# A change to a kernel

A Trainium2 kernel in raw Bass. Each change is traced through the code before it is run; then its result is given, and at the end why.

## The inputs

From the reference program:

~~~python
kernel_name = 'mk_perceiver_d1_seqx_r4_85c551'
~~~

The reference program's inputs, by name, type and shape:

~~~text
x: float32 [64, 32, 256]
ctx_1024: float32 [64, 257, 256]
L0_xattn_Wq: float32 [256, 256]
L0_xattn_bq: float32 [256]
L0_xattn_Wk: float32 [256, 256]
L0_xattn_bk: float32 [256]
L0_xattn_Wv: float32 [256, 256]
L0_xattn_bv: float32 [256]
L0_attn_Wq: float32 [256, 256]
L0_attn_bq: float32 [256]
L0_attn_Wk: float32 [256, 256]
L0_attn_bk: float32 [256]
L0_attn_Wv: float32 [256, 256]
L0_attn_bv: float32 [256]
L0_attn_Wo: float32 [256, 256]
L0_attn_bo: float32 [256]
L0_ffn_gate_W: float32 [256, 8]
L0_ffn_W1: float32 [8, 256, 512]
L0_ffn_b1: float32 [8, 512]
L0_ffn_W2: float32 [8, 512, 256]
L0_ffn_b2: float32 [8, 256]
~~~

## The kernel

This version passes the check below. Parts that the changes do not touch are left out, as marked.

~~~python
from contextlib import ExitStack
import numpy as np
import concourse.bass as bass
from concourse import mybir
ALU = mybir.AluOpType
ACT = mybir.ActivationFunctionType
AX = mybir.AxisListType
F32 = mybir.dt.float32
BF16 = mybir.dt.bfloat16
I32 = mybir.dt.int32
U32 = mybir.dt.uint32
P = 128
B, T, D = 64, 32, 256
S = 257
H, DH = 16, 16
E, HID = 8, 512
N = B * T
GB = P // T
G = N // P
# ... lines 20 to 25 left out
LOOK = 12
RING = 4
TABLE = TILES
SLOTS = E * N + TABLE * P
EARLY = LOOK
# ... lines 31 to 86 left out
    def count(self, before=0):
        return self.i * 2 + (self.c + 1 - before)
    def visits(self):
        return self.i + (self.c // 2 + 1)
    def index(self):
        return self.i * 2 + self.c
class Tile:
    def __init__(self, i, c):
        self.i, self.c, self.pair, self.ring, self.slot = i, c, c % 2, c % RING, c % LOOK
    def index(self):
        return self.i * LOOK + self.c
    def count(self, before=0):
        return self.i * LOOK + (self.c + 1 - before)
# ... lines 100 to 103 left out
    def pair_visits(self, before=0):
# ... lines 105 to 128 left out
def group(n):
    return Group(n // 2, n % 2)
def early(n):
    return Tile(0, n)
# ... lines 133 to 143 left out
def perceiver_layer(nc, x, ctx, consts, slots_init, xWq, xbq, xWk, xbk, xWvT, xbv, WqT, bq, WkT, bk, WvT, bv, WoT, bo,
# ... lines 145 to 147 left out
    with ExitStack() as stack:
# ... lines 149 to 236 left out
        earlier = sb("earlier", [P, P], BF16)
# ... lines 238 to 266 left out
        table = sb("table", [1, 2, TABLE], I32)
        w1 = sb("w1", [P, E, DC, HID])
        w2 = sb("w2", [P, E, HID // P, D])
        b1_cols = sb("b1_cols", [P, E, HID // P])
        w1_now = ctx_in[:, 0].rearrange("p b s d -> p (b s d)").rearrange("p (t c n) -> p t c n", t=2, c=DC)
# ... lines 272 to 283 stand in the diff
        w = TOP * GC * D
        choices = [c.rearrange("p (k g d) -> p k g d", k=TOP, g=GC) for c in (
            unused[:, 0:w], unused[:, w:2 * w], k_heads[:].rearrange("p c h n -> p (c h n)"),
            v_heads[:].rearrange("p b c h w -> p (b c h w)")[:, 0:w])]
        turn = [ps("turn0"), ps("turn1")]
        xa = [ps("xa0"), ps("xa1")]
        pair = ps("sa01", (P, 2, 512))
        sa = [pair[:, 0], pair[:, 1], ps("sa2")]
        att = pair[:, :, 0:D].rearrange("p r (h k) -> p r h k", k=T)
# ... lines 293 to 301 left out
        def turn_bank(t):
            return turn[0] if isinstance(t.i, int) and t.index() < EARLY else turn[t.pair]
        def down_bank(t):
            return turn[1] if isinstance(t.i, int) and t.index() < APART else exp_bank[t.pair]
# ... lines 306 to 312 left out
        names = ("stats1 mv1 eps1 rstd1 xn1 xn1T_ps xn1T_ready x_bv_ready qbk0 qkT_ps qkT_ready "
                 "turned ctxT_ready scores smax_ready ebias_ready probs_ready recip1 probsT_ps probsT_ready "
                 "mix_ps mix_ready mixT_ps mixT_ready xv_ps x1_ready "
                 "stats2 mv2 eps2 rstd2 xn2_ready xn2T_ps xn2T_ready x1_bo_ready k_ps q_ps v_ps qT_ready bvo_ps bo_ready last_ps last_ready "
                 "k_heads_ready v_heads_ready att_ps att_max_ready att_sub_ready att_exp_ready "
                 "att_scale_ready attT_ps attT_ready y_ps y_ready yT_ps yT_ready o_ps x2_ready "
                 "stats3 mv3 eps3 rstd3 xn3_ready x3_ready "
                 "xn3T_ps xn3T_ready logits_ps logit_bias_ready gate_exp_ready "
# ... lines 321 to 327 stand in the diff
        scattered = [sem("scattered0"), sem("scattered1")]
        ids_loaded = [sem(f"ids_loaded{n}") for n in range(LOOK)]
        gathered = [sem(f"gathered{n}") for n in range(RING)]
        scattered_out = [sem("scattered_out0"), sem("scattered_out1")]
        choice_loaded = [sem(f"choice_loaded{n}") for n in range(COMBINE)]
# ... lines 333 to 344 left out
        def _(sp):
            sp.dma_start(raw_wq[:], xWq.rearrange("(c p) d -> p c d", p=P)).then_inc(xw_in, 16)
            sp.dma_start(raw_wk[:], xWk.rearrange("(c p) d -> p c d", p=P)).then_inc(xw_in, 16)
            def load_x(g):
                sp.dma_start(x_in[:, g.p], x[bass.ds(g.index() * P, P)]).then_inc(x_loaded[g.p], 16)
            def load_context(g):
                src = ctx[bass.ds(g.index() * GB, GB)]
# ... lines 352 to 354 left out
            def load_last_rows(g):
                src = ctx[bass.ds(g.index() * GB, GB)]
                sp.dma_start(ctx_last[:, g.p], src[:, S - 1:S].broadcast_to([GB, T, D])).then_inc(last_loaded[g.p], 16)
# ... lines 358 to 369 left out
            with nc.allow_non_contiguous_dma(reason="bias columns"):
# ... lines 371 to 377 left out
            sp.dma_start(xbv_rows[:], xbv.unsqueeze(0).broadcast_to([P, D])).then_inc(rows_in, 16)
            sp.dma_start(bo_rows[:], bo.unsqueeze(0).broadcast_to([P, D])).then_inc(rows_in, 16)
# ... lines 380 to 386 left out
            with nc.allow_non_contiguous_dma(reason="bias columns"):
# ... lines 388 to 391 left out
            def load_routing(a):
# ... lines 393 to 398 left out
                if a.index() in (2, 3):
                    with nc.allow_non_contiguous_dma(reason="bias columns"):
                        for m in range(a.index() % 2 * 2, a.index() % 2 * 2 + 2):
                            sp.dma_start(b1_cols[:, :, m], b1[:, m * P:(m + 1) * P].rearrange("e p -> p e")).then_inc(exp_b_in, 16)
            def store(d):
                sp.wait_ge(s["xn3_ready"], d.count())
                sp.dma_start(normed_rows[bass.ds(d.index() * P, P)], xn3[:, d.p]).then_inc(rows_stored[d.p], 16)
            def load_expert(a):
# ... lines 407 to 409 left out
                if a.p == 1:
                    sp.dma_start(b2_rows[:, e].rearrange("p e n -> p (e n)"), b2[e].broadcast_to([P, D])).then_inc(exp_b_in, 16)
            def slot(a, b, d, c, f):
                following = a is not None and not (isinstance(a.i, int) and a.index() + 2 >= G)
# ... lines 414 to 424 left out
            def load_ids(t, first):
                sp.dma_start(ids[:, t.slot], slots[bass.ds(first, P)]).then_inc(ids_loaded[t.slot], 16)
# ... lines 427 to 436 left out
            for n in range(EARLY, TILES):
                done = early(n - LOOK)
                sp.wait_ge(scattered_out[done.pair], done.pair_visits() * 16)
                load_ids(Tile(n // LOOK, n % LOOK), first_slot(early(n)))
            def load_chunk(q):
                wait_scattered(sp, tiles_until(q))
                wait(sp, s["combined"], q + 1 - CHUNKS)
# ... lines 444 to 446 left out
            def store_chunk(q):
                sp.wait_ge(s["combined"], q + 1)
# ... lines 449 to 455 left out
        def _(pool):
# ... lines 457 to 462 left out
            def rstd_of(g, n):
                pool.wait_ge(s[f"mv{n}"], g.count())
                nc.gpsimd.tensor_tensor(var_eps[:, n - 1], mean_var[:, n - 1, 1:2], eps[:], ALU.add).then_inc(s[f"eps{n}"], 1)
                pool.wait_ge(s[f"eps{n}"], g.count())
                nc.gpsimd.tensor_tensor(rstd[:, n - 1], var_eps[:, n - 1], power[:], ALU.pow).then_inc(s[f"rstd{n}"], 1)
            def residual1(g):
                pool.wait_ge(x_loaded[g.p], g.visits() * 16)
                nc.gpsimd.tensor_tensor(x_bv[:, g.p], x_in[:, g.p], xbv_rows[:], ALU.add).then_inc(s["x_bv_ready"], 1)
# ... lines 471 to 483 left out
            def residual2(a):
# ... lines 485 to 487 left out
                nc.gpsimd.tensor_tensor(x1_bo[:, a.p], x1[:, a.p], bo_rows[:], ALU.add).then_inc(s["x1_bo_ready"], 1)
            def residual3(d):
                pool.wait_ge(s["xn3_ready"], d.count())
                nc.gpsimd.tensor_tensor(x3[:, bass.ds(d.index(), 1)], x2[:, d.p].unsqueeze(1), xn3[:, d.p].unsqueeze(1), ALU.add).then_inc(s["x3_ready"], 1)
# ... lines 492 to 513 left out
            def gather(t):
# ... lines 515 to 521 left out
                if isinstance(t.i, int) and RING <= t.index() < EARLY + RING:
                    pool.wait_ge(s["xgT_ps"], t.count(RING))
                wait_apart(pool, ids_loaded[t.slot], t.slot_visits() * 16, pool_passed)
                nc.gpsimd.indirect_dma_start(
                    out=xg[:, t.ring], out_offset=None, in_=rows,
                    in_offset=bass.IndirectOffsetOnAxis(ap=ids[:, t.slot, 0:1], axis=0)).then_inc(gathered[t.ring], 16)
            def gather_after(t):
                pool.wait_ge(s["xgT_ps"], t.count())
                gather(t.ahead(RING))
            def scatter_out(t):
                wait_apart(pool, s["exp_scaled_ready"], t.count(), pool_passed)
                nc.gpsimd.indirect_dma_start(
                    out=choice_rows, out_offset=bass.IndirectOffsetOnAxis(ap=ids[:, t.slot, 2:3], axis=0),
                    in_=exp_scaled[:, t.pair], in_offset=None).then_inc(scattered_out[t.pair], 16)
# ... lines 536 to 549 left out
        def _(act):
            act.wait_ge(fused, 1)
            nc.scalar.activation(wqk[:], xa[0][:].rearrange("p (c d) -> p c d", c=DC), ACT.Copy, scale=SCALE).then_inc(fused_copied, 1)
# ... lines 553 to 555 left out
            def with_bias(dst, bank, bias, ready, done, g):
                act.wait_ge(s[ready], g.count())
                for c in range(DC):
                    last = nc.scalar.activation(dst[:, c], bank[:, c * P:(c + 1) * P], ACT.Identity, bias=bias[:, c:c + 1])
# ... lines 560 to 563 left out
            def turned_last(g):
# ... lines 565 to 568 left out
                nc.scalar.copy(ctxT[:, g.p, :, :, S - 1],
                               last_keysT[:, :, bass.ds(g.index() * GB, GB)].rearrange("p c b -> p b c")).then_inc(s["ctxT_ready"], 1)
            def flat(ap):
                return ap[:].rearrange("p c t -> p (c t)")
            def norm1T(a):
                copy_out(flat(xn1T), xa[0], D, "xn1T_ps", "xn1T_ready", a)
            def norm2T(b):
                copy_out(flat(xn2T), sa[0], D, "xn2T_ps", "xn2T_ready", b)
            def norm3T(c):
                copy_out(flat(xn3T), gp, D, "xn3T_ps", "xn3T_ready", c)
            def queries(a):
                if isinstance(a.i, int) and a.index() == 0:
                    act.wait_ge(bias_copied, 3)
                with_bias(qkT, xa[1], bqk, "qkT_ps", "qkT_ready", a)
# ... lines 583 to 597 left out
            def cross_exp(a):
                act.wait_ge(s["ebias_ready"], a.count())
                nc.scalar.activation(probs[:], xa[0][:, 0:S], ACT.Exp, bias=ebias[:],
                                     accum_out=ssum[:, 0:1]).then_inc(s["probs_ready"], 1)
            def cross_probsT(a):
                copy_out(flat(probsT), xa[1], D, "probsT_ps", "probsT_ready", a)
            def cross_mixT(a):
                copy_out(flat(mixT), xa[0], D, "mixT_ps", "mixT_ready", a)
            def gates_exp(c):
                act.wait_ge(s["logit_bias_ready"], c.count())
                nc.scalar.activation(gate_exp[:], gp[:, 3 * P:3 * P + E], ACT.Exp, bias=logit_bias[:],
# ... lines 609 to 624 left out
            def slot(a, b, d, c, f):
                if b is None:
                    run((cross_exp, a), (queries, f), (turned0, f), (cross_probsT, a), (turned1, f), (turned_last, f), (cross_mixT, a),
                        (turned2, f), (turned3, f))
                    return
                own = None if isinstance(a.i, int) and a.index() == 1 else a
                run((norm1T, own), (self_weightsT, d), (norm3T, c), (queries, own), (turned0, f), (norm2T, b), (cross_exp, a), (gates_exp, c),
                    (cross_probsT, a), (turned1, f), (self_yT, d), (cross_mixT, a), (turned_last, f), (turned2, f), (turned3, f),
# ... lines 633 to 642 stand in the diff
                    current_w1(after)
                    expert_xT(after)
            def current_w1(t):
                if isinstance(t.i, int) and t.index() == 0:
                    act.wait_ge(w1_in, E * 16)
                    act.wait_ge(s["table_ready"], 1)
                if isinstance(t.i, int) and t.index() == EARLY:
                    act.wait_ge(s["table_ready"], 3)
                e = act.value_load(table[0:1, 0, bass.ds(t.index(), 1)], min_val=0, max_val=E - 1)
                wait(act, s["hid_ps"], t.count(2))
                nc.scalar.copy(w1_now[:, t.pair].unsqueeze(1), w1[:, bass.ds(e, 1)]).then_inc(s["w1_ready"], 1)
            def expert_xT(t):
                if isinstance(t.i, int) and 2 <= t.index() <= EARLY + 1:
                    act.wait_ge(s["hid_ps"], t.count(2))
                act.wait_ge(s["xgT_ps"], t.count())
                nc.scalar.copy(xgT[:, t.pair], turn_bank(t)[:, 0:D].rearrange("p (c t) -> p c t", c=DC)).then_inc(s["xgT_ready"], 1)
            run((norm3T, group(12)), (self_weightsT, group(13)), (norm1T, group(15)), (queries, group(15)), (norm2T, group(14)),
                (gates_exp, group(12)), (cross_exp, group(15)), (cross_probsT, group(15)), (self_yT, group(13)), (cross_mixT, group(15)),
                (current_w1, early(0)), (current_w1, early(1)), (self_exp, group(14)), (expert_xT, early(0)), (expert_xT, early(1)),
                (values, group(14)), (norm2T, group(15)), (self_weightsT, group(14)), (norm3T, group(13)), (expert_xT, early(2)),
# ... lines 663 to 670 stand in the diff
                (current_w1, early(13)), (expert_xT, early(12)), (relu, early(10)), (relu, early(11)), (expert_xT, early(13)))
            tiles(act, step)
            wait_scattered(act, TILES)
            act.wait_ge(s["combined"], COMBINE - CHUNKS)
            load_choice(act, 1, COMBINE - 1)
        @block.vector
        def _(dve):
# ... lines 678 to 690 left out
            def bias_score(g):
                dve.wait_ge(s["xn1"], g.count())
                nc.vector.tensor_tensor_reduce(out=xn1_bk[:], in0=xn1[:, g.p], in1=wqbk_rows[:], scale=1.0, scalar=0.0,
                                               op0=ALU.mult, op1=ALU.add, accum_out=qbk[:, g.p, 0:1]).then_inc(s["qbk0"], 1)
            def bias_score_end(g):
                dve.wait_ge(s["qbk0"], g.count())
                nc.vector.tensor_tensor(qbk[:, g.p, 1:2], qbk[:, g.p, 0:1], bqbk[:], ALU.add)
# ... lines 698 to 711 left out
            def constant_tables(a):
# ... lines 713 to 715 left out
                nc.vector.tensor_copy(v_heads[:, :, :, :, DH].rearrange("p b c h -> p (b c) h"),
                                      vhead_mask.unsqueeze(1).broadcast_to([P, GB * H // HQ, HQ])).then_inc(s["tables_set"], 1)
                nc.vector.tensor_copy(k_ropes[:], k_rope.unsqueeze(2).broadcast_to([P, HQ, GB, T])).then_inc(s["tables_set"], 1)
                dve.wait_ge(s["tables_set"], 3)
            def gate_sum_of(c):
                dve.wait_ge(s["gate_exp_ready"], c.count())
                nc.vector.reciprocal(gate_sum[:, 1:2], gate_sum[:, 0:1]).then_inc(s["gate_recip"], 1)
            def gates_of(c):
                dve.wait_ge(s["gate_recip"], c.count())
                nc.vector.tensor_scalar(gates[:], gate_exp[:], gate_sum[:, 1:2], None, ALU.mult).then_inc(s["gates_ready"], 1)
            def largest_gates(c):
                wait_apart(dve, s["gates_ready"], c.count(), dve_passed)
                nc.vector.max(top_gates[:], gates[:]).then_inc(s["top_gates_ready"], 1)
            def largest_experts(c):
                wait_apart(dve, s["top_gates_ready"], c.count(), dve_passed)
                nc.vector.max_index(top_experts[:], top_gates[:], gates[:]).then_inc(s["top_index"], 1)
                nc.vector.tensor_scalar(top_sum[:, 0:1], top_gates[:, 0:1], top_gates[:, 1:2], 1e-8, ALU.add, ALU.add).then_inc(s["top_sum_ready"], 1)
            def weights_sum(c):
# ... lines 734 to 737 left out
            def chosen_rows(c):
# ... lines 739 to 742 left out
            def routed_rows(c):
                dve.wait_ge(s["chosen_ready"], c.count() * TOP)
                nc.vector.tensor_tensor(routed[:], chosen[:, 0], chosen[:, 1], ALU.add).then_inc(s["routed_ready"], 1)
            def slot_rows(c):
# ... lines 747 to 749 left out
                nc.vector.tensor_copy(slot_row[:, c.p, :, 0:3:2].unsqueeze(1), tokens[:, bass.ds(c.index(), 1)]).then_inc(s["row_ready"], 1)
            def routed_sum(c):
                dve.wait_ge(s["routed_ready"], c.count())
                nc.vector.tensor_tensor(routed_before[:, 1 - c.p], routed_before[:, c.p], routed[:], ALU.add).then_inc(s["routed_sum"], 1)
            def gate_places(c):
# ... lines 755 to 758 left out
                if isinstance(c.i, int) and c.index() == EARLY_GROUPS - 1:
                    nc.vector.tensor_scalar(counts[:], gp[0:1, 3 * P + 2 * E:3 * P + 3 * E], 1.0 - P, None, ALU.add).then_inc(s["table_step"], 1)
                nc.vector.tensor_tensor(places[:], gp[:, 3 * P + E:3 * P + 2 * E], cst[:, C_FIRST:C_FIRST + E], ALU.add).then_inc(s["places_ready"], 1)
            def own_places(c):
# ... lines 763 to 765 left out
                for k in range(TOP):
                    nc.vector.tensor_tensor_reduce(out=own_place[:, k], in0=chosen[:, k], in1=places[:], scale=1.0, scalar=0.0,
                                                   op0=ALU.mult, op1=ALU.add, accum_out=place[:, k:k + 1]).then_inc(s["place_ready"], 1)
            def own_slots(c):
                dve.wait_ge(s["place_ready"], c.count() * TOP)
                nc.vector.tensor_copy(place_slot[:, c.p], place[:]).then_inc(s["place_slot_ready"], 1)
            def queries_of(b):
# ... lines 773 to 781 left out
                if isinstance(b.i, int) and b.index() == 0:
                    dve.wait_ge(s["bvo_ps"], 1)
                    dve.wait_ge(rows_in, 48)
                    nc.vector.tensor_tensor(bo_rows[:], gp[:, 0:D], bo_rows[:], ALU.add).then_inc(s["bo_ready"], 1)
            def keys_of(b, k):
                dve.wait_ge(s["k_ps"], b.count())
                nc.vector.scalar_tensor_tensor(
                    out=k_heads[:, k], in0=sa[0][:, D + k * P:D + (k + 1) * P].unsqueeze(1).broadcast_to([P, HQ, P]),
                    scalar=b_cols[:, 1, k:k + 1], in1=k_ropes[:].rearrange("p h b t -> p h (b t)"),
                    op0=ALU.add, op1=ALU.mult).then_inc(s["k_heads_ready"], 1)
            def cross_largest(a):
                dve.wait_ge(s["scores"], a.count())
                nc.vector.tensor_reduce(smax[:], xa[0][:, 0:S], AX.X, ALU.max, negate=True).then_inc(s["smax_ready"], 1)
            def cross_bias(a):
                dve.wait_ge(s["smax_ready"], a.count())
                nc.vector.tensor_scalar(ebias[:], smax[:], qbk[:, a.p, 1:2], qbk[:, a.p, 1:2], ALU.subtract, ALU.add).then_inc(s["ebias_ready"], 1)
# ... lines 798 to 800 left out
            def less_largest(b):
# ... lines 802 to 805 left out
            def logits_largest(c):
# ... lines 807 to 811 left out
            def cross_mix(a):
                dve.wait_ge(last_loaded[a.p], a.visits() * 16)
                dve.wait_ge(s["mix_ps"], a.count())
                nc.vector.scalar_tensor_tensor(out=mix[:], in0=ctx_last[:, a.p], scalar=probs[:, S - 1:S],
                                               in1=xa[0][:, 0:D], op0=ALU.mult, op1=ALU.add).then_inc(s["mix_ready"], 1)
            def cross_end(a):
# ... lines 818 to 820 left out
                nc.vector.scalar_tensor_tensor(out=x1[:, a.p], in0=xa[1][:, 0:D], scalar=ssum[:, 1:2], in1=x_bv[:, a.p],
                                               op0=ALU.mult, op1=ALU.add).then_inc(s["x1_ready"], 1)
# ... lines 823 to 829 left out
            def self_scaled(d):
                heads = sa[2][:, 0:H * (DH + 1)].rearrange("p (h w) -> p h w", w=DH + 1)
                dve.wait_ge(s["att_scale_ready"], d.count())
                nc.vector.tensor_tensor(as_heads(y[:], H, DH), heads[:, :, 0:DH],
                                        att_scale[:].unsqueeze(2).broadcast_to([P, H, DH]), ALU.mult).then_inc(s["y_ready"], 1)
            def self_end(d):
# ... lines 836 to 839 left out
                nc.vector.tensor_tensor(x2[:, d.p], sa[2][:, 0:D], x1_bo[:, d.p], ALU.add).then_inc(s["x2_ready"], 1)
            def norm3(d):
# ... lines 842 to 845 left out
            def normed3(d):
# ... lines 847 to 849 left out
            def keys_first(b):
# ... lines 851 to 857 left out
            def mean3(d):
# ... lines 859 to 872 left out
            def tiles_of_experts(done):
# ... lines 874 to 878 left out
                nc.vector.tensor_reduce(tile_count[:], started[:], AX.X, ALU.add).then_inc(s["table_step"], 1)
# ... lines 880 to 882 left out
                nc.vector.tensor_scalar(row_skip[:], tile_count[:], -float(P), float(N), ALU.mult, ALU.add).then_inc(s["table_step"], 1)
                dve.wait_ge(s["table_step"], done + 4)
                nc.vector.tensor_reduce(tile_end[:], up_to[:], AX.X, ALU.add).then_inc(s["table_step"], 1)
                dve.wait_ge(s["table_step"], done + 6)
                return done + 6
            def tiles_passed(done):
                n = EARLY
                nc.vector.tensor_tensor(passed[:, 0:n, 0:E], tile_number[:, 0:n].unsqueeze(2).broadcast_to([1, n, E]),
                                        tile_end[:].unsqueeze(1).broadcast_to([1, n, E]), ALU.is_ge).then_inc(s["table_step"], 1)
                dve.wait_ge(s["table_step"], done + 1)
                nc.vector.tensor_tensor(passed_rows[:, 0:n, 0:E], passed[:, 0:n, 0:E], row_skip[:].unsqueeze(1).broadcast_to([1, n, E]),
                                        ALU.mult).then_inc(s["table_step"], 1)
                nc.vector.tensor_reduce(tile_expert[:, 0:n], passed[:, 0:n, 0:E], AX.X, ALU.add).then_inc(s["table_step"], 1)
                dve.wait_ge(s["table_step"], done + 2)
                nc.vector.tensor_reduce(tile_row[:, 0:n], passed_rows[:, 0:n, 0:E], AX.X, ALU.add).then_inc(s["table_step"], 1)
                dve.wait_ge(s["table_step"], done + 4)
                return done + 4
            def early_table():
                done = tiles_passed(tiles_of_experts(1))
                nc.vector.tensor_scalar(table[:, 0, 0:EARLY], tile_expert[:, 0:EARLY], float(E - 1), None, ALU.min)
                nc.vector.scalar_tensor_tensor(out=table[:, 1, 0:EARLY], in0=tile_number[:, 0:EARLY], scalar=float(P), in1=tile_row[:, 0:EARLY],
                                               op0=ALU.mult, op1=ALU.add).then_inc(s["table_ready"], 1)
                nc.vector.tensor_scalar(early_count[:], tile_end[:], float(EARLY), None, ALU.min).then_inc(s["table_step"], 1)
# ... lines 906 to 908 left out
                nc.vector.tensor_scalar(tile_start[:], tile_number, early_count[:, 0:1], float(P), ALU.add, ALU.mult).then_inc(s["table_step"], 1)
            EARLY_STEPS = 14
            def late_stages():
# ... lines 912 to 914 left out
                nc.vector.tensor_tensor(begun[:], so_far[:].unsqueeze(2).broadcast_to([1, STAGES, N // P]),
                                        cst[0:1, C_FULL:C_FULL + N // P].unsqueeze(1).broadcast_to([1, STAGES, N // P]),
                                        ALU.is_gt).then_inc(s["table_step"], 1)
                dve.wait_ge(s["table_step"], done + 3)
                nc.vector.tensor_reduce(until[:, E:E + STAGES], begun[:], AX.X, ALU.add).then_inc(s["table_step"], 1)
# ... lines 920 to 922 left out
                nc.vector.tensor_tensor(stage_up_to[:], stage_tiles[:].rearrange("p (s e) -> p s e", e=E).unsqueeze(2).broadcast_to([1, len(CUTS), E, E]),
                                        cst[0:1, C_UP_TO:C_UP_TO + E * E].rearrange("p (a b) -> p a b", a=E).unsqueeze(1).broadcast_to([1, len(CUTS), E, E]),
                                        ALU.mult).then_inc(s["table_step"], 1)
                dve.wait_ge(s["table_step"], done + 6)
                nc.vector.tensor_reduce(stage_end[:].rearrange("p (s e) -> p s e", e=E), stage_up_to[:], AX.X, ALU.add).then_inc(s["table_step"], 1)
                dve.wait_ge(s["table_step"], done + 7)
                for n in range(E, STAGES, E):
                    nc.vector.tensor_scalar(stage_end[:, n:n + E], stage_end[:, n:n + E], stage_end[:, n - 1:n], None, ALU.add).then_inc(s["table_step"], 1)
                    dve.wait_ge(s["table_step"], done + 7 + n // E)
                nc.vector.tensor_tensor(stage_gap[:], until[:, E:E + STAGES], stage_end[:], ALU.subtract).then_inc(s["table_step"], 1)
                nc.vector.tensor_scalar(stage_start[:, STAGES:STAGES + 1], stage_end[:, STAGES - 1:STAGES], -float(P), float(E * N), ALU.mult, ALU.add).then_inc(s["table_step"], 1)
                dve.wait_ge(s["table_step"], done + 10)
                nc.vector.scalar_tensor_tensor(out=stage_start[:, 0:STAGES].rearrange("p (s e) -> p s e", e=E),
                                               in0=stage_gap[:].rearrange("p (s e) -> p s e", e=E), scalar=float(P),
                                               in1=first.unsqueeze(1).broadcast_to([1, len(CUTS), E]), op0=ALU.mult, op1=ALU.add).then_inc(s["table_step"], 1)
# ... lines 938 to 940 left out
            def late_table():
# ... lines 942 to 944 left out
                nc.vector.tensor_tensor(passed[:], tile_number.unsqueeze(2).broadcast_to([1, LATE, STAGES]),
                                        stage_end[:].unsqueeze(1).broadcast_to([1, LATE, STAGES]), ALU.is_ge).then_inc(s["table_step"], 1)
                dve.wait_ge(s["table_step"], done + 1)
                nc.vector.tensor_tensor(passed_rows[:], passed[:], stage_skip[:].unsqueeze(1).broadcast_to([1, LATE, STAGES]),
                                        ALU.mult).then_inc(s["table_step"], 1)
                dve.wait_ge(s["table_step"], done + 2)
                nc.vector.tensor_reduce(tile_row[:], passed_rows[:], AX.X, ALU.add).then_inc(s["table_step"], 1)
                dve.wait_ge(s["table_step"], done + 3)
                nc.vector.tensor_tensor(table[:, 1, EARLY:TABLE], tile_start[:], tile_row[:], ALU.add).then_inc(s["table_ready"], 1)
                nc.vector.tensor_tensor(late_row[:], tile_start[:], tile_row[:], ALU.add).then_inc(s["table_step"], 1)
                dve.wait_ge(s["table_step"], done + 4)
                nc.vector.tensor_tensor(past[:], late_row[:].unsqueeze(2).broadcast_to([1, LATE, E - 1]),
                                        first[:, 1:E].unsqueeze(1).broadcast_to([1, LATE, E - 1]), ALU.is_ge).then_inc(s["table_step"], 1)
                dve.wait_ge(s["table_step"], done + 5)
                nc.vector.tensor_reduce(tile_expert[:], past[:], AX.X, ALU.add).then_inc(s["table_step"], 1)
                dve.wait_ge(s["table_step"], done + 6)
# ... lines 961 to 979 stand in the diff
                        combine(q)
            def combine(q):
                if q == 0:
                    dve.wait_ge(s["x3_ready"], G)
                part = slice(q * GC, (q + 1) * GC)
                both = choices[q % CHUNKS]
                dve.wait_ge(choice_loaded[q], 16 * TOP)
                nc.vector.tensor_tensor(both[:, 0], both[:, 0], both[:, 1], ALU.add).then_inc(s["first_added"], 1)
                dve.wait_ge(s["first_added"], q + 1)
                nc.vector.tensor_tensor(x3[:, part], x3[:, part], both[:, 0], ALU.add).then_inc(s["combined"], 1)
            def expert_out(t):
                e = expert_of(t)
                dve.wait_ge(s["exp_ps"], t.count())
                nc.vector.tensor_tensor(exp_out[:, t.pair].unsqueeze(1), down_bank(t)[:, 0:D].unsqueeze(1), b2_rows[:, bass.ds(e, 1)], ALU.add).then_inc(s["exp_out_ready"], 1)
                dve.wait_ge(s["exp_out_ready"], t.count())
                wait(dve, scattered_out[t.pair], t.pair_visits(1) * 16)
                nc.vector.tensor_scalar(exp_scaled[:, t.pair], exp_out[:, t.pair], ids[:, t.slot, 1:2].bitcast(F32), None, ALU.mult).then_inc(s["exp_scaled_ready"], 1)
# ... lines 997 to 999 left out
            def last_stages(g):
                late_stages()
            def last_table(g):
                late_table()
                dve.wait_ge(s["table_ready"], 3)
            run((first_table, group(15)), (logits_largest, group(12)), (cross_largest, group(15)), (cross_bias, group(15)),
                (keys_second, group(14)), (self_sums, group(13)), (gate_sum_of, group(12)), (self_scaled, group(13)), (gates_of, group(12)),
                (queries_of, group(14)), (keys_first, group(14)), (cross_mix, group(15)), (largest_gates, group(12)), (cross_sum, group(15)),
# ... lines 1008 to 1032 stand in the diff
            mm = nc.tensor.matmul
            def transposes(bank, src, n=DC):
                for c in range(n):
                    last = nc.tensor.transpose(bank[:, c * P:(c + 1) * P], src[:, c * P:(c + 1) * P], ident)
                return last
            def keep_busy(n):
# ... lines 1039 to 1043 left out
            for m in range(DC):
                for k in range(DC):
                    last = mm(xa[0][:, m * D:(m + 1) * D], raw_wq[:, k, m * P:(m + 1) * P], raw_wk[:, k], start=(k == 0), stop=(k == DC - 1))
# ... lines 1047 to 1059 left out
            for k in range(DC):
                bk_all = raw_b[:, 1, k:k + 1].broadcast_to([P, P])
                mm(gp[:, 0:D], bk_all, raw_wq[:, k], start=(k == 0), stop=(k == DC - 1))
            for k in range(DC):
                bk_all = raw_b[:, 1, k:k + 1].broadcast_to([P, P])
# ... lines 1065 to 1077 left out
            def norm1T(a):
                pe.wait_ge(s["xn1"], a.count())
                transposes(xa[0], xn1[:, a.p]).then_inc(s["xn1T_ps"], 1)
            def queries(a):
# ... lines 1082 to 1084 left out
                project(xa[1], 0, wqk, xn1T).then_inc(s["qkT_ps"], 1)
# ... lines 1086 to 1101 left out
            def norm3T(c):
# ... lines 1103 to 1140 left out
            def ranks(c):
                wait(pe, s["routed_sum"], c.count(1))
# ... lines 1143 to 1161 left out
            def cross_probsT(a):
# ... lines 1163 to 1165 left out
                transposes(xa[1], probs[:], SK).then_inc(s["probsT_ps"], 1)
# ... lines 1167 to 1174 left out
            def cross_mixT(a):
                pe.wait_ge(s["mix_ready"], a.count())
                transposes(xa[0], mix[:]).then_inc(s["mixT_ps"], 1)
            def cross_out(a):
# ... lines 1179 to 1181 left out
                for k in range(DC):
                    last = mm(xa[1][:, 0:D], mixT[:, k], w_xv[:, k], start=(k == 0), stop=(k == DC - 1))
                last.then_inc(s["xv_ps"], 1)
            def self_scores(b):
# ... lines 1186 to 1189 left out
                for r in range(2):
                    mm(sa[r][:, 0:D], query_rows[:], causal_low[:].unsqueeze(1).broadcast_to([P, H // 2, T]), start=True, stop=False)
# ... lines 1192 to 1228 left out
            def slot(a, b, d, c, f):
                if b is None:
# ... lines 1231 to 1234 left out
                run((norm1T, own), (self_weightsT, d), (norm3T, c), (queries, own), (self_mix, d), (turn0, f), (cross_scores, a), (norm2T, b),
# ... lines 1236 to 1238 left out
            def expert_of(t):
                return pe.value_load(table[0:1, 0, bass.ds(t.index(), 1)], min_val=0, max_val=E - 1)
            def turn_rows(t):
                if isinstance(t.i, int) and 0 < t.index() <= EARLY:
                    pe.wait_ge(s["xgT_ready"], t.index())
                if isinstance(t.i, int) and t.index() == EARLY + 1:
                    pe.wait_ge(s["exp_out_ready"], APART)
                pe.wait_ge(gathered[t.ring], t.ring_visits() * 16)
                transposes(turn_bank(t), xg[:, t.ring]).then_inc(s["xgT_ps"], 1)
            def up_half(t, half):
                for m in range(half * 2, half * 2 + 2):
                    for k in range(DC):
                        last = mm(xa[t.pair][:, m * P:(m + 1) * P], w1_now[:, t.pair, k, m * P:(m + 1) * P], xgT[:, t.pair, k],
                                  start=(k == 0), stop=(k == DC - 1))
                return last
            def up_first(t):
# ... lines 1255 to 1261 stand in the diff
            def up_rest(t):
                up_half(t, 1).then_inc(s["hid_ps"], 1)
            def up(t):
                pe.wait_ge(s["w1_ready"], t.count())
                pe.wait_ge(s["xgT_ready"], t.count())
                up_half(t, 0)
                up_rest(t)
            def down_half(t, half):
                e = expert_of(t)
                for k in range(half * 2, half * 2 + 2):
                    last = mm(down_bank(t)[:, 0:D].unsqueeze(1), hid_relu[:, t.pair, k], w2[:, bass.ds(e, 1), k], start=(k == 0), stop=(k == HID // P - 1))
                return last
            def down_first(t):
# ... lines 1275 to 1277 left out
                elif t.index() < APART:
                    pe.wait_ge(s["exp_out_ready"], t.count(1))
# ... lines 1280 to 1282 left out
                elif t.index() >= APART + 2:
                    pe.wait_ge(s["exp_out_ready"], t.count(2))
                pe.wait_ge(s["hid_ready"], t.count())
                down_half(t, 0)
            def down_rest(t):
                down_half(t, 1).then_inc(s["exp_ps"], 1)
            def step(t, following, after, ahead):
                if following is not None:
                    up(following)
                if after is not None:
                    turn_rows(after)
                e = expert_of(t)
                pe.wait_ge(s["hid_ready"], t.count())
                for k in range(HID // P):
                    last = mm(down_bank(t)[:, 0:D].unsqueeze(1), hid_relu[:, t.pair, k], w2[:, bass.ds(e, 1), k], start=(k == 0), stop=(k == HID // P - 1))
                last.then_inc(s["exp_ps"], 1)
            run((norm1T, group(15)), (norm3T, group(12)), (self_weightsT, group(13)), (queries, group(15)), (self_mix, group(13)),
                (norm2T, group(14)), (cross_scores, group(15)), (logits_rows, group(12)), (self_keys, group(14)), (self_queries, group(14)),
                (cross_probsT, group(15)), (self_yT, group(13)), (cross_mix, group(15)), (self_scores, group(14)), (cross_mixT, group(15)),
                (self_out, group(13)), (cross_out, group(15)), (self_values, group(14)), (turn_rows, early(0)), (self_weightsT, group(14)),
                (ranks, group(12)), (up_first, early(0)), (turn_rows, early(1)), (up_rest, early(0)), (norm2T, group(15)),
                (up_first, early(1)), (turn_rows, early(2)), (up_rest, early(1)), (norm3T, group(13)), (self_keys, group(15)),
# ... lines 1305 to 1308 left out
                (turn_rows, early(5)), (norm3T, group(14)), (up_rest, early(4)), (logits_rows, group(14)), (self_mix, group(15)),
                (turn_rows, early(6)), (down_first, early(2)), (up_first, early(5)), (self_yT, group(15)), (down_rest, early(2)),
                (self_out, group(15)), (up_rest, early(5)), (down_first, early(3)), (up_first, early(6)), (ranks, group(14)),
                (down_rest, early(3)), (turn_rows, early(7)), (norm3T, group(15)), (up_rest, early(6)), (logits_rows, group(15)),
# ... lines 1313 to 1344 left out
~~~

## The check

Each version is built for the chip and then run in the instruction-level simulator with its race detector on. The run must end, and the outputs must be finite and agree with the reference within bounds. A version can fail by a data race, a semaphore race, a deadlock, NaN or inf, wrong values, a read of memory that it has not written, or a refusal by the build. The simulator fills memory that was never written with NaN and refuses most reads of bytes that still belong to an earlier tile.

## Change 1, to the kernel above

~~~diff
--- before.py
+++ after.py
@@ -272,12 +272,11 @@
         b2_rows = sb("b2_rows", [P, E, D])
         ids = sb("ids", [P, LOOK, 3], I32)
         reused = ctxT[:].rearrange("p g b c s -> p (g b c s)")
-        widths = (RING * D, 2 * D, 2 * D, 2 * HID, 2 * HID)
-        xg, xgT, exp_out, hid, hid_relu = (reused[:, sum(widths[:n]):sum(widths[:n + 1])] for n in range(len(widths)))
+        widths = (RING * D, 2 * D, 2 * D, 2 * HID)
+        xg, xgT, exp_out, hid_relu = (reused[:, sum(widths[:n]):sum(widths[:n + 1])] for n in range(len(widths)))
         xg = xg.rearrange("p (t d) -> p t d", t=RING)
         xgT = xgT.rearrange("p (t c n) -> p t c n", t=2, c=DC)
         exp_out = exp_out.rearrange("p (t d) -> p t d", t=2)
-        hid = hid.rearrange("p (t c n) -> p t c n", t=2, c=HID // P)
         hid_relu = hid_relu.rearrange("p (t c n) -> p t c n", t=2, c=HID // P)
         exp_scaled = sb("exp_scaled", [P, 2, D])
         unused = ctx_in[:, 1].rearrange("p b s d -> p (b s d)")
@@ -321,7 +320,7 @@
                  "gate_recip gates_ready top_gates_ready top_index top_expert_ready chosen_ready routed_ready tables_set "
                  "routed_sum rank_ps places_ready place_ready place_slot_ready top_sum_ready top_recip row_ready "
                  "table_step table_ready "
-                 "xgT_ps xgT_ready w1_ready hid_ps hid_biased hid_ready exp_ps exp_out_ready exp_scaled_ready first_added combined")
+                 "xgT_ps xgT_ready w1_ready hid_ps hid_ready exp_ps exp_out_ready exp_scaled_ready first_added combined")
         rows_stored = [sem("rows_stored0"), sem("rows_stored1")]
         spare_ready, gate_in, w1_in, w2_in, exp_b_in, tri_ready = (
             sem(n) for n in ("spare_ready", "gate_in", "w1_in", "w2_in", "exp_b_in", "tri_ready"))
@@ -633,10 +632,16 @@
                     (self_exp, b), (values, b))
             pipeline(act, slot)
             def relu(t):
+                if isinstance(t.i, int) and t.index() == 0:
+                    act.wait_ge(exp_b_in, (E + HID // P) * 16)
+                e = act.value_load(table[0:1, 0, bass.ds(t.index(), 1)], min_val=0, max_val=E - 1)
                 if isinstance(t.i, int) and 2 <= t.index() < EARLY:
                     act.wait_ge(s["exp_ps"], t.count(2))
-                act.wait_ge(s["hid_biased"], t.count())
-                nc.scalar.activation(hid_relu[:, t.pair], hid[:, t.pair], ACT.Relu).then_inc(s["hid_ready"], 1)
+                act.wait_ge(s["hid_ps"], t.count())
+                for m in range(HID // P):
+                    last = nc.scalar.activation(hid_relu[:, t.pair, m], xa[t.pair][:, m * P:(m + 1) * P], ACT.Relu,
+                                                bias=b1_cols[:, bass.ds(e, 1), m])
+                last.then_inc(s["hid_ready"], 1)
             def step(t, following, after, ahead):
                 relu(t)
                 if after is not None:
@@ -663,8 +668,8 @@
                 (relu, early(0)), (current_w1, early(2)), (gates_exp, group(13)), (self_yT, group(14)), (expert_xT, early(3)),
                 (relu, early(1)), (current_w1, early(3)), (current_w1, early(4)), (self_exp, group(15)), (values, group(15)),
                 (self_weightsT, group(15)), (expert_xT, early(4)), (relu, early(2)), (norm3T, group(14)), (expert_xT, early(5)),
-                (current_w1, early(5)), (gates_exp, group(14)), (expert_xT, early(6)), (current_w1, early(6)), (self_yT, group(15)),
-                (relu, early(3)), (relu, early(4)), (current_w1, early(7)), (expert_xT, early(7)), (norm3T, group(15)),
+                (current_w1, early(5)), (gates_exp, group(14)), (expert_xT, early(6)), (relu, early(3)), (current_w1, early(6)), (self_yT, group(15)),
+                (relu, early(4)), (current_w1, early(7)), (expert_xT, early(7)), (norm3T, group(15)),
                 (gates_exp, group(15)), (relu, early(5)), (current_w1, early(8)), (expert_xT, early(8)), (expert_xT, early(9)),
                 (relu, early(6)), (current_w1, early(9)), (expert_xT, early(10)), (relu, early(7)), (current_w1, early(10)),
                 (expert_xT, early(11)), (current_w1, early(11)), (relu, early(8)), (current_w1, early(12)), (relu, early(9)),
@@ -961,19 +966,8 @@
                 nc.vector.tensor_copy(table[:, 0, EARLY:TABLE], tile_expert[:]).then_inc(s["table_ready"], 1)
             def expert_of(t):
                 return dve.value_load(table[0:1, 0, bass.ds(t.index(), 1)], min_val=0, max_val=E - 1)
-            def hidden(t):
-                if isinstance(t.i, int) and t.index() == 0:
-                    dve.wait_ge(exp_b_in, (E + HID // P) * 16)
-                e = expert_of(t)
-                if isinstance(t.i, int) and 2 <= t.index() <= EARLY:
-                    dve.wait_ge(s["hid_ready"], t.count(2))
-                dve.wait_ge(s["hid_ps"], t.count())
-                nc.vector.tensor_tensor(hid[:, t.pair].unsqueeze(1), xa[t.pair][:].rearrange("p (e c n) -> p e c n", e=1, c=HID // P),
-                                        b1_cols[:, bass.ds(e, 1)].unsqueeze(3).broadcast_to([P, 1, HID // P, P]), ALU.add).then_inc(s["hid_biased"], 1)
             sums = {33: (0,), 34: (1,), 35: (2, 3), 36: (4,), 37: (5,), 38: (6, 7)}
             def step(t, following, after, ahead):
-                if following is not None:
-                    hidden(following)
                 expert_out(t)
                 if isinstance(t.i, int):
                     for q in sums.get(t.index(), ()):
@@ -1008,25 +1002,22 @@
                 (largest_experts, group(12)), (self_largest, group(14)), (less_largest, group(14)), (weights_sum, group(12)),
                 (cross_end, group(15)), (self_end, group(13)), (chosen_rows, group(12)), (norm2, group(15)), (routed_rows, group(12)),
                 (mean2, group(15)), (slot_rows, group(12)), (routed_sum, group(12)), (norm3, group(13)), (normed2, group(15)),
-                (mean3, group(13)), (gate_places, group(12)), (normed3, group(13)), (hidden, early(0)), (keys_first, group(15)),
+                (mean3, group(13)), (gate_places, group(12)), (normed3, group(13)), (keys_first, group(15)),
                 (logits_largest, group(13)), (keys_second, group(15)), (self_sums, group(14)), (gate_sum_of, group(13)),
                 (own_places, group(12)), (own_slots, group(12)), (queries_of, group(15)), (self_scaled, group(14)), (gates_of, group(13)),
-                (expert_out, early(0)), (largest_gates, group(13)), (hidden, early(1)), (self_largest, group(15)), (self_end, group(14)),
-                (less_largest, group(15)), (largest_experts, group(13)), (norm3, group(14)), (mean3, group(14)), (hidden, early(2)),
-                (weights_sum, group(13)), (normed3, group(14)), (chosen_rows, group(13)), (routed_rows, group(13)), (gate_places, group(13)),
-                (hidden, early(3)), (expert_out, early(1)), (logits_largest, group(14)), (own_places, group(13)), (self_sums, group(15)),
-                (slot_rows, group(13)), (gate_sum_of, group(14)), (self_scaled, group(15)), (hidden, early(4)), (gates_of, group(14)),
+                (expert_out, early(0)), (largest_gates, group(13)), (self_largest, group(15)), (self_end, group(14)),
+                (less_largest, group(15)), (largest_experts, group(13)), (norm3, group(14)), (mean3, group(14)),                 (weights_sum, group(13)), (normed3, group(14)), (chosen_rows, group(13)), (routed_rows, group(13)), (gate_places, group(13)),
+                (expert_out, early(1)), (logits_largest, group(14)), (own_places, group(13)), (self_sums, group(15)),
+                (slot_rows, group(13)), (gate_sum_of, group(14)), (self_scaled, group(15)), (gates_of, group(14)),
                 (routed_sum, group(13)), (largest_gates, group(14)), (largest_experts, group(14)), (weights_sum, group(14)),
                 (expert_out, early(2)), (own_slots, group(13)), (self_end, group(15)), (norm3, group(15)), (chosen_rows, group(14)),
-                (mean3, group(15)), (slot_rows, group(14)), (routed_rows, group(14)), (hidden, early(5)), (normed3, group(15)),
+                (mean3, group(15)), (slot_rows, group(14)), (routed_rows, group(14)), (normed3, group(15)),
                 (gate_places, group(14)), (routed_sum, group(14)), (expert_out, early(3)), (own_places, group(14)),
-                (logits_largest, group(15)), (hidden, early(6)), (gate_sum_of, group(15)), (gates_of, group(15)), (own_slots, group(14)),
+                (logits_largest, group(15)), (gate_sum_of, group(15)), (gates_of, group(15)), (own_slots, group(14)),
                 (largest_gates, group(15)), (largest_experts, group(15)), (weights_sum, group(15)), (chosen_rows, group(15)),
                 (slot_rows, group(15)), (routed_rows, group(15)), (expert_out, early(4)), (gate_places, group(15)), (own_places, group(15)),
-                (own_slots, group(15)), (hidden, early(7)), (last_stages, group(15)), (expert_out, early(5)), (last_table, group(15)), (hidden, early(8)),
-                (hidden, early(9)), (expert_out, early(6)), (hidden, early(10)), (routed_sum, group(15)), (expert_out, early(7)),
-                (hidden, early(11)), (expert_out, early(8)), (expert_out, early(9)), (expert_out, early(10)), (hidden, early(12)),
-                (expert_out, early(11)))
+                (own_slots, group(15)), (last_stages, group(15)), (expert_out, early(5)), (last_table, group(15)),                 (expert_out, early(6)), (routed_sum, group(15)), (expert_out, early(7)),
+                (expert_out, early(8)), (expert_out, early(9)), (expert_out, early(10)),                 (expert_out, early(11)))
             tiles(dve, step)
         @block.tensor
         def _(pe):
@@ -1255,7 +1246,7 @@
                 if t.index() < 2:
                     pe.wait_ge(s["mixT_ready"] if t.index() == 0 else s["x1_ready"], G)
                 else:
-                    pe.wait_ge(s["hid_biased"], t.count(2))
+                    pe.wait_ge(s["hid_ready"], t.count(2))
                 pe.wait_ge(s["w1_ready"], t.count())
                 pe.wait_ge(s["xgT_ready"], t.count())
                 up_half(t, 0)
~~~

### Trace

1. The hunks, in order.
- 272: `hid` leaves the `ctxT` carve. `hid_relu` moves down by 2*HID elements, and the total use shrinks.
- 321: semaphore `hid_biased` goes.
- 633: ACT `relu` gains the `exp_b_in` wait and a `value_load` of the table. It then waits on `hid_ps` and issues four activations from PSUM `xa[t.pair]` with `bias=b1_cols[:, bass.ds(e, 1), m]`.
- 663: ACT order, `(relu, early(3))` moves ahead of `current_w1(6)` and `self_yT(15)`.
- 961 and 1008: DVE `hidden` and all its calls go.
- 1255: PE `up_first` waits on `hid_ready` instead of `hid_biased`.

2. Arithmetic. Formerly relu took xa + b1 from `hid`, with b1 broadcast along n for each chunk c. Now chunk m uses columns `m*P:(m+1)*P` and a [P, 1] bias. An ACTIVATE computes func(scale*in + bias), so the value is the same Relu(x + b1). The four outputs `hid_relu[:, t.pair, m]`, m = 0..3, each [P, 128], cover the block that down reads as `hid_relu[:, t.pair, k]`. Values agree.

3. Operand legality. The Trainium skill (ScalarE: Activation LUTs) allows a bias as a `[128,1]` per-partition pointer, and ScalarE reads PSUM. `b1_cols` is fp32 by the default of `sb`, as far as its printed call shows. The output lies in the `ctxT` carve, in SBUF. The new element is a register-held offset inside a bias pointer. The printed code uses such offsets for main operands: `w1[:, bass.ds(e, 1)]` on ACT, `b2_rows[:, bass.ds(e, 1)]` on DVE. No printed line uses one in a scalar pointer, and the skill states no rule for it. This remains a residual doubt, with no printed fact against it.

4. Who writes `b1_cols` and the table before relu? Relu(0) waits `exp_b_in` for (8 + 4)*16 = 192, which covers four b1 loads and eight b2 loads. `current_w1(early(0))` stands earlier on ACT and waits `table_ready` 1, covering entries 0..11. `current_w1(early(12))` waits `table_ready` 3 before relu(12) in the loop. Both reads are ordered.

5. Waits removed from DVE. `hidden(0)` held the only DVE wait on `exp_b_in`, and `expert_out` reads `b2_rows`. Is that read still ordered? `expert_out(0)` waits `exp_ps` 1. PE raised it after `hid_ready` 1, which ACT raised after its 192. The chain holds. The DVE table reads follow `first_table`, written on DVE itself; the lines that close it are partly left out, but `expert_out(0)` had `expert_of` before as well. Its `exp_ps` wait can only be met after ACT saw `table_ready`. However, a `value_load` issued before that wait needs its own order: `e = expert_of(t)` is the first line of `expert_out`. `first_table` is first in the DVE list, and its body is left out. Formerly `hidden(0)` did its `expert_of` with only the `exp_b_in` wait ahead of it, which does not cover the table. So the table order came from elsewhere, and remains there.

6. `xa` reuse by up. `up_first(5)` needs `hid_ready >= 5 + 1 - 2 = 4`, so relu(3) has read `xa[1]`. The increment sits on the fourth activation; the skill gives ScalarE's queue as strict FIFO, and the kernel's `with_bias` counts in the same manner. In the loop, `up(t+1)` has no such wait. PE step(t-1) waited `hid_ready` for t-1, which frees the bank of equal parity. For t = 12: `up(13)` needs relu(11), and `down(11)` waited for it before the loop. Covered.

7. `hid_relu` reuse. Early tiles 2..11 keep the `exp_ps` wait. For t >= 12 the old order came partly through DVE: `hidden(t)` followed `expert_out(t-2)`. Does a race open? `hid_ps(13)` is raised by `up(13)` in PE step(12), after `down(11)`. The TensorE page of the Trainium skill states that MATMULs start and end in program order, so `hid_ps(13)` implies that `down(11)` has read `hid_relu[1]`. Middle trip t = 20: `up(20)` in step(19) follows `down(18)` of step(18). Last tile: the same. Only relu(12) against `down(10)` depends on the left-out tail of the PE list. There `up_first(12)` waits for relu(10); the order against `down(10)` is not printed.

8. PSUM banks: ACT now reads `xa` where DVE did. The writers are PE `up` before (`hid_ps`) and PE after (`hid_ready`). `expert_out` and `expert_xT` use other banks. At the handover from groups, `up_first(0)` and `(1)` keep `mixT_ready` and `x1_ready`. No collision appears.

9. Deadlock: ACT order now gates PE. `up_first(5)` needs relu(3). Ahead of it on ACT stand `gates_exp(14)` and `expert_xT(6)`. PE has `logits_rows(14)` and `turn_rows(6)` before `up_first(5)`, and `down(1)` before `down_first(2)`. Had relu(3) stayed behind `self_yT(15)`, PE's `self_yT`, after `up_first(5)`, would have closed a cycle. The move removes it.

10. `up_first(6)` needs relu(4): ahead are `current_w1(6)`, needing up(4), and `self_yT(15)`. PE issues both before `up_first(6)`, and `down_rest(2)` too. `up_first(7)` needs relu(5), behind `norm3T(15)` and `gates_exp(15)`. PE prints `norm3T(15)` and `logits_rows(15)` before any `up_first(7)`, and `down_rest(3)` as well. `up_first(4)` needs relu(2), just after `expert_xT(4)`, which it needs anyhow; `down(0)` also has to come first, in left-out lines.

11. `up_first(8)` needs relu(6), behind `expert_xT(9)`; so `turn_rows(9)` has to precede it on PE. Likewise `turn_rows(10)` before `up_first(9)` and `turn_rows(11)` before `up_first(10)`. Those lines are left out. The printed part has both patterns: `turn_rows(6)` before `up_first(5)`, yet `up_first(6)` before `turn_rows(7)`. The cycle stays possible, not shown.

12. The DVE list only lost instructions. `expert_out(2)` formerly came after `hidden(4)`; now it waits `exp_ps` 3 directly. Its output bank and `exp_scaled` waits are unchanged. Nothing waits on `hid_biased` in printed lines. `hid` is not read in them either.

13. Weighing: no printed line gives a fault. The riskiest new access is the `hid_relu` write in the loop, closed from tile 13 on by `hid_ps` through PE's program order. The open risks are the order of relu(12) against `down(10)`, a cycle in the left-out PE list (tiles 8 to 10) and the register-held bias offset. The repositioned relu(3) breaks the one cycle that the printed lines would have formed. The forecast is a pass, with deadlock the next likeliest.

Verdict before the run: it passes the check (chance of passing: 60 in 100).

### Result

The version failed with a data race.

~~~text
PsumBankConflict: PSUM bank conflict (core 0): PE WRITE(sa2) and the earlier DVE READ(sa2) both use PSUM bank 6, partitions 0-31, and nothing orders them: the earlier instruction is DVE instruction #802 and engine PE is only synchronized with DVE instructions through #800.
Prior Instruction I-5488 : DVE TensorTensor out=[dt.float32@ctxT_set+1536:[[4112, 128], [1, 256]]] in=[dt.float32@sa2_set:[[512, 128], [1, 256]], dt.float32@b2_rows_set:R[DVE_tmp_5493][[2048, 128], [1, 256]]] op=AluOpType.add  update:S[exp_out_ready]++1
Current Instruction I-8723 :  PE Matmult out=[dt.float32@sa2_set:[[512, 128], [1, 256]]] in=[dt.float32@w2_set:R[PE_tmp_8721][[8192, 128], [1, 256]], dt.float32@ctxT_set+2048:[[4112, 128], [1, 128]]] start_tensor_calc=True stop_tensor_calc=False tile_size=(128, 128) tile_position=(0, 0) 
~~~

## Why change 1 failed

Another version passed the same check. Against the failing version:

~~~diff
--- before.py
+++ after.py
@@ -1283,6 +1283,7 @@
                 if after is not None:
                     turn_rows(after)
                 e = expert_of(t)
+                pe.wait_ge(s["exp_out_ready"], t.count(2))
                 pe.wait_ge(s["hid_ready"], t.count())
                 for k in range(HID // P):
                     last = mm(down_bank(t)[:, 0:D].unsqueeze(1), hid_relu[:, t.pair, k], w2[:, bass.ds(e, 1), k], start=(k == 0), stop=(k == HID // P - 1))
~~~

The tail of PE `step` writes `down_bank(t)` with `start=(k == 0)` after waiting only on `hid_ready`. That bank was last read by `expert_out(t-2)`, which has the same parity.

Before the change, `hidden(t)` stood behind `expert_out(t-2)` on the Vector queue. `hid_biased`, then `hid_ready`, therefore also told PE that this read was over. The new `relu(t)` waits on `hid_ps`, which PE itself raises, so that link is gone.

The first case is likely tile 12. `expert_out` issues two compute instructions, an add and a scale, and `expert_out(9)` and `(10)` are adjacent in the list. If `APART`, which is not printed, is at most 9, the wait `t.count(2)` at tile 11 in `down_first` gives 10, which reaches the add of tile 9 (#800). The add of tile 10 is then #802. Offsets 1536 and 2048 are `exp_out` and `hid_relu` for pair 0, which fits even tiles.

The added `pe.wait_ge(s["exp_out_ready"], t.count(2))` asks for 11 at tile 12. It restores the order, so it is a cure.

The deciding rule is in the message and in the Trainium skill (PSUM): a TensorE write and a VectorE read of one bank and quadrant need ordering. On a chip an overlap raises `PSUM_COLLISION` and corrupts the read, and an earlier write would destroy the sum. That was not run, and it needs the Vector engine to lag.

The trace in hindsight. Step 7 wrote that "`hidden(t)` followed `expert_out(t-2)`", which is exactly the lost edge, but tested it only for `hid_relu`. Step 8 then said "`expert_out` and `expert_xT` use other banks", and looked only for conflicts over `xa`, so its "No collision appears" was false. Step 12 said of `expert_out(2)` that "Its output bank and `exp_scaled` waits are unchanged". The explicit waits were indeed unchanged, but the step did not go on to the tiles of the loop, where the implied order on the output bank was lost. Step 13's "no printed line gives a fault" was therefore false, and its riskiest access, the `hid_relu` write, was the wrong one.

No step asked what keeps `step`'s matmul off the bank that `expert_out(t-2)` reads. The printed contrast shows it: `down_first` has `pe.wait_ge(s["exp_out_ready"], t.count(2))` for `t.index() >= APART + 2`, while `step` has only `hid_ready`, and `relu(t)` no longer waits on a Vector instruction that stands behind `expert_out(t-2)`.

The cycle left open in step 11 did not occur: the passing version keeps the same ACT and PE lists and passed. The register-held bias offset of step 3 is in that version too. The checks of `xa` reuse in step 6 hold.

To carry over. When a stage moves from one engine to another, list what its old semaphore implied about every earlier instruction on the old engine's queue, PSUM reads included. Then find, for each later writer of those banks, a wait that still carries that order.
